# A change to a kernel

A Trainium2 kernel in raw Bass. Each change is traced through the code before it is run; then its result is given, and at the end why.

## The inputs

The reference program's inputs, by name, type and shape:

~~~text
L0_attn_x: float32 [8, 1024, 128]
L0_attn_Qw: float32 [128, 128]
L0_attn_Kw: float32 [128, 128]
L0_attn_Vw: float32 [128, 128]
L0_ffn_Wg: float32 [16, 128]
L0_ffn_bias_corr: float32 [16]
L0_ffn_W1: float32 [16, 64, 128]
L0_ffn_W2: float32 [16, 128, 64]
L0_ffn_Ws1: float32 [128, 128]
L0_ffn_Ws2: float32 [128, 128]
~~~

## The kernel

This version passes the check below. Parts that the changes do not touch are left out, as marked.

~~~python
from contextlib import ExitStack
import concourse.bass as bass
from concourse import mybir
# ... lines 4 to 9 stand in the diff
P = 128
LN_EPS = 1e-5
TOPK_G = 2
TOPK = 4
N_GRP = 4
# ... lines 15 to 35 stand in the diff
        self.sT_done = sem(tag + "sT_done")
        self.sq_done = sem(tag + "sq_done")
        self.glo_done = sem(tag + "glo_done")
# ... lines 39 to 42 left out
class AttentionSems:
    def __init__(self, sem):
        self.stat = sem("a_stat")
        self.var_done = sem("a_var_done")
        self.rstd_done = sem("a_rstd_done")
# ... lines 48 to 64 left out
def macaron_kernel(nc, x, Qw, Kw, Vw, Wg, bias_corr, W1, W2, Ws1, Ws2, out):
    B, S, D = x.shape
    E, I, _ = W1.shape
    NT = B * S // P
    TG = 4
    GT = TG * P
    NG = NT // TG
    F = E * I + Ws1.shape[0]
    NCH = F // P
    NC = E * I // P
    TH = 3
    FT = F // TH
    NU = TG * TH
    XE = F // I
# ... lines 79 to 86 stand in the diff
    x_v = x.rearrange("b (t p) d -> p (b t) d", p=P)
    out_v = out.rearrange("b (t p) d -> p (b t) d", p=P)
    with ExitStack() as ctx:
        def sb(name, shape, dt=F32):
            return ctx.enter_context(nc.sbuf_tensor(name, shape, dt))
        def sem(name):
            return ctx.enter_context(nc.semaphore(name))
        x_sb = sb("x_sb", [P, NT + PADT, D])
# ... lines 95 to 97 left out
        qk_raw = sb("qk_raw", [P, 2, D])
        wg_raw = sb("wg_raw", [E, D])
        w1_hi = sb("w1_hi", [P, NCH, P], F32R)
# ... lines 101 to 108 stand in the diff
        m_lo = sb("m_lo", [P, P], F32R)
        vw = sb("vw", [P, D])
        bias_bc = sb("bias_bc", [P, E])
        ident = sb("ident", [P, P])
        identb = sb("identb", [P, P], BF16)
        maskb = sb("maskb", [P, P], BF16)
# ... lines 115 to 128 stand in the diff
        top1 = sb("top1", [P, TG * N_GRP])
        top2a = sb("top2a", [P, TG * N_GRP])
        top2b = sb("top2b", [P, TG * N_GRP])
        gscore = sb("gscore", [P, TG, N_GRP])
# ... lines 133 to 139 stand in the diff
        wanted = sb("wanted", [P, TG, 8])
# ... lines 141 to 163 stand in the diff
        uT = sb("uT", [P, 2, HQ * P])
        psum = ctx.enter_context(nc.psum_tensor("psum", [P, 8, 512], F32))
        up_ps = [psum[:, 0, :], psum[:, 1, :]]
        sT_ps = [psum[:, 2, :], psum[:, 3, :]]
        o_ps = [psum[:, 4, :], psum[:, 5, :]]
        tr_ps = psum[:, 6, :]
        lg_ps = psum[:, 7, :]
# ... lines 171 to 178 left out
        wt_done, wt_hi, wt_free = sem("wt_done"), sem("wt_hi"), sem("wt_free")
        m_done, m_copied, m_hi_done, m_ready = sem("m_done"), sem("m_copied"), sem("m_hi_done"), sem("m_ready")
        stored = sem("stored")
        FF = [FfnSems(sem, "f0_"), FfnSems(sem, "f1_")]
        AT = AttentionSems(sem)
        def wait(eng, s, value):
            if not (isinstance(value, int) and value <= 0):
                eng.wait_ge(s, value)
        block = ctx.enter_context(nc.Block())
        @block.sync
        def _(sp):
            for g in range(2):
                sp.dma_start(x_sb[:, TG * g:TG * (g + 1), :], x_v[:, TG * g:TG * (g + 1), :]).then_inc(x_in[g], 16)
# ... lines 192 to 194 left out
            for g in range(2, 4):
                sp.dma_start(x_sb[:, TG * g:TG * (g + 1), :], x_v[:, TG * g:TG * (g + 1), :]).then_inc(x_in[g], 16)
            sp.dma_start(x_sb[:, 4 * TG:NT, :], x_v[:, 4 * TG:NT, :]).then_inc(x_rest, 16)
            def store(g):
                sp.wait_ge(FF[1].res_done, g + 1)
                sp.dma_start(out_v[:, bass.ds(g * TG, TG), :], x_sb[:, bass.ds(g * TG, TG), :]).then_inc(stored, 16)
            with sp.Fori(0, NG) as g:
                store(g)
            sp.wait_ge(stored, 16 * NG)
        @block.gpsimd
        def _(pool):
            nc.gpsimd.memset(ident[:], 0.0).then_inc(self_done, 1)
# ... lines 207 to 213 stand in the diff
                                    pattern=[[-1, P]], channel_multiplier=1).then_inc(const_done, 1)
            nc.gpsimd.affine_select(out=maskb[:], in_=maskb[:], compare_op=ALU.is_ge, fill=MASKED, base=0,
                                    pattern=[[-1, P]], channel_multiplier=1).then_inc(const_done, 1)
# ... lines 217 to 231 stand in the diff
                                            ALU.subtract).then_inc(F.glo_done, 1)
                def body(i, last):
                    for u in range(UN):
                        g = i * UN + u
                        for c in range(NCH):
                            j = u * NCH + c
# ... lines 238 to 251 stand in the diff
                with pool.Fori(1, NG // UN - 1) as i:
                    body(i, False)
                body(NG // UN - 1, True)
            ffn(FF[0])
            with pool.Fori(0, B + 1) as n:
                inv_std(AT, n, QT)
            ffn(FF[1])
        @block.scalar
        def _(sc):
            copy = lambda o, i, scale=1.0: nc.scalar.activation(o, i, ACT.Copy, scale=scale)
            sc.dma_start(w2_raw[:, 0:NC, :].rearrange("h c (j i) -> h (c j) i", i=I),
                         W2.rearrange("e h i -> h e i")).then_inc(w2_in, 16)
            sc.dma_start(w2_raw[:, NC, :], Ws2).then_inc(w2_in, 16)
            sc.dma_start(wg_raw[:], Wg).then_inc(small_in, 16)
            sc.dma_start(bias_bc[:], bias_corr.rearrange("(a e) -> a e", a=1).broadcast_to([P, E])).then_inc(small_in, 16)
            sc.dma_start(qk_raw[:, 0, :], Qw).then_inc(small_in, 16)
            sc.dma_start(qk_raw[:, 1, :], Kw).then_inc(small_in, 16)
            sc.dma_start(vw[:], Vw).then_inc(small_in, 16)
            sc.wait_ge(const_done, 5)
            copy(identb[:], ident[:]).then_inc(m_copied, 1)
            for w in range(5):
                sc.wait_ge(wt_done, w + 1)
                src = up_ps[w % 2]
                if w < 2:
                    copy(w1_hi[:, 4 * w:4 * w + 4, :].rearrange("p c n -> p (c n)"), src).then_inc(wt_hi, 1)
                elif w < 4:
                    copy(w2_hi[:, 4 * (w - 2):4 * (w - 2) + 4, :].rearrange("p c n -> p (c n)"), src).then_inc(wt_hi, 1)
                else:
                    copy(w1_hi[:, NC, :], src[:, 0:P])
# ... lines 281 to 299 stand in the diff
                    wait(sc, F.oTr_done, g)
                    copy(oT[:], o_ps[u]).then_inc(F.oT_copied, 1)
                def square(m, j):
                    sc.wait_ge(F.sT_done, m + 1)
                    wait(sc, F.down_done, m + 1 - RING)
                    nc.scalar.activation(g_hi[:, j % RING, :], sT_ps[j % 2], ACT.Square)
                    nc.scalar.activation(g_f[:, j % RING, :], sT_ps[j % 2], ACT.Square).then_inc(F.sq_done, 1)
                def body(i, first, last):
                    for u in range(UN):
                        g = i * UN + u
                        for c in range(NCH):
                            j = u * NCH + c
                            if c == 0 and not (first and u == 0):
                                oT_copy(g - 1, 1 - u)
                            if not (last and j + AHEAD >= UN * NCH):
# ... lines 315 to 326 stand in the diff
                with sc.Fori(1, NG // UN - 1) as i:
                    body(i, False, False)
                body(NG // UN - 1, False, True)
                oT_copy(NG - 1, (NG - 1) % UN)
            def attention():
                A = AT
                def z_hi_copy(b, u, half):
                    sc.wait_ge(A.t_done, 2 * b + half + 1)
                    copy(z_hi[:, u, half * 512:half * 512 + 512], misc_ps).then_inc(A.zhi_done, 1)
                def q_hi_copy(b, u, half):
                    sc.wait_ge(A.q_done, 2 * b + half + 1)
                    copy(q_hi[:, u, half * 512:half * 512 + 512], misc_ps).then_inc(A.qhi_done, 1)
                def uT_copy(b, half):
                    sc.wait_ge(A.u_done, 2 * b + half + 1)
                    wait(sc, A.out_done, 2 * (b - 1) + half + 1)
                    copy(uT[:, half, :], u_ps).then_inc(A.uT_done, 1)
                def exp(b, t, u):
                    m = QT * b + t
                    sc.wait_ge(A.max_done, m + 1)
                    wait(sc, A.tp_done, m + 1 - PR)
                    w = (t + 1) * P
                    nc.scalar.activation(prob[:, t % PR, 0:w], sc_ps[t % 2][:, 0:w], ACT.Exp, bias=nmax[:, u, t:t + 1],
                                         accum_out=rsum[:, u, t:t + 1]).then_inc(A.exp_done, 1)
                def pT_copy(b, t):
                    m = QT * b + t
                    half, q0 = t // HQ, (t % HQ) * P
                    sc.wait_ge(A.tp_done, m + 1)
                    if t % HQ == 0:
                        wait(sc, A.u_done, 2 * (b - 1) + half + 1)
                    copy(pT[half][:, 0:t + 1, q0:q0 + P],
# ... lines 357 to 383 left out
                with sc.Fori(1, B // UN) as i:
                    body(i, False)
                pT_copy(B - 1, QT - 2)
                uT_copy(B - 1, 0)
                pT_copy(B - 1, QT - 1)
                uT_copy(B - 1, 1)
            ffn(FF[0])
            attention()
            ffn(FF[1])
        @block.vector
        def _(v):
            tt = nc.vector.tensor_tensor
            f32 = lambda ap: ap.bitcast(F32)
            v.wait_ge(const_done, 5)
            nc.vector.memset(cand[:, :, E:E + 4], ABSENT).then_inc(FF[0].stat, 1)
            nc.vector.memset(wanted[:, :, 4:8], ABSENT).then_inc(FF[0].stat, 1)
            n_const = 2
            v.wait_ge(FF[0].stat, n_const)
            def lo_parts(w):
                v.wait_ge(wt_hi, w + 1)
                src = up_ps[w % 2]
                if w < 2:
                    cs = slice(4 * w, 4 * w + 4)
                    flat = lambda a: a[:, cs, :].rearrange("p c n -> p (c n)")
                    tt(flat(w1_lo), src, f32(flat(w1_hi)), ALU.subtract).then_inc(wt_free, 1)
                elif w < 4:
                    cs = slice(4 * (w - 2), 4 * (w - 2) + 4)
                    flat = lambda a: a[:, cs, :].rearrange("p c n -> p (c n)")
                    tt(flat(w2_lo), src, f32(flat(w2_hi)), ALU.subtract).then_inc(wt_free, 1)
# ... lines 413 to 420 stand in the diff
                for t in range(tiles):
                    nc.vector.bn_stats(bn[:, t, :], x_sb[:, bass.ds(tile0 + t, 1), :].rearrange("p t d -> p (t d)")).then_inc(S_.stat, 1)
            def norm_mean(S_, n, tiles, base):
                v.wait_ge(S_.stat, base + n * (2 * tiles) + tiles)
                carry()
                for t in range(tiles):
                    nc.vector.bn_aggr(mv[:, t, :], bn[:, t, :]).then_inc(S_.stat, 1)
            def norm_eps(S_, n, tiles, base):
                v.wait_ge(S_.stat, base + (n + 1) * (2 * tiles))
                nc.vector.tensor_scalar(mv[:, 0:tiles, 1], mv[:, 0:tiles, 1], LN_EPS, None, ALU.add).then_inc(S_.var_done, 1)
            def norm_apply(S_, n, tile0, tiles, dst, done):
                v.wait_ge(S_.rstd_done, n + 1)
                for t in range(tiles):
                    ins = nc.vector.tensor_scalar(dst[:, t, :], x_sb[:, bass.ds(tile0 + t, 1), :].rearrange("p t d -> p (t d)"),
                                                  mv[:, t, 0:1], rstd[:, t:t + 1], ALU.subtract, ALU.mult)
                ins.then_inc(done, 1)
# ... lines 437 to 526 stand in the diff
                        v.wait_ge(F.scw_done, g + 1)
                        wait(v, F.sT_done, NCH * (g - 1))
                    v.wait_ge(F.up_done, NU * g + j + 1)
                    e = FT // I
                    wide = lambda a: a.rearrange("p (e i) -> p e i", i=I)
                    nc.vector.scalar_tensor_tensor(
                        wide(s_sb[:, u, t, third * FT:(third + 1) * FT]), wide(up_ps[j % 2][:, 0:FT]), 0.0,
                        scw[:, u, t, third * e:(third + 1) * e].unsqueeze(2).to_broadcast([P, e, I]),
                        ALU.max, ALU.mult).then_inc(F.s_done, 1)
                def residual(g):
                    v.wait_ge(F.oTr_done, g + 1)
                    xs = x_sb[:, bass.ds(g * TG, TG), :].rearrange("p t d -> p (t d)")
                    nc.vector.scalar_tensor_tensor(xs, tr_ps, 0.5, xs, ALU.mult, ALU.add).then_inc(F.res_done, 1)
                def body(i, first, last):
                    for u in range(UN):
                        g = i * UN + u
                        for j in range(NU):
                            if not (last and u == UN - 1):
# ... lines 545 to 585 stand in the diff
                    v.wait_ge(m_hi_done, 1)
                    tt(m_lo[:], m_f[:], f32(m_hi[:]), ALU.subtract).then_inc(m_ready, 1)
                body(0, True, False)
                with v.Fori(1, NG // UN - 1) as i:
                    body(i, False, False)
                body(NG // UN - 1, False, True)
                residual(NG - 1)
            def attention():
                A = AT
                def z_lo_part(b, u, half):
                    v.wait_ge(A.zhi_done, 2 * b + half + 1)
                    cs = slice(half * 512, half * 512 + 512)
                    tt(z_lo[:, u, cs], misc_ps, f32(z_hi[:, u, cs]), ALU.subtract).then_inc(A.zlo_done, 1)
                def q_lo_part(b, u, half):
                    v.wait_ge(A.qhi_done, 2 * b + half + 1)
                    cs = slice(half * 512, half * 512 + 512)
                    tt(q_lo[:, u, cs], misc_ps, f32(q_hi[:, u, cs]), ALU.subtract).then_inc(A.qlo_done, 1)
# ... lines 603 to 606 left out
                def norm(b, u):
                    wait(v, A.u_done, 2 * (b - 1))
                    norm_stats(A, b, b * QT, QT)
                    norm_mean(A, b, QT, 0)
                    norm_eps(A, b, QT, 0)
                    norm_apply(A, b, b * QT, QT, zn[:, u], A.zn_done)
                def finish(b, u, half):
                    v.wait_ge(A.exp_done, QT * b + HQ * (half + 1))
                    nc.vector.reciprocal(rinv[:, half, :], rsum[:, u, half * HQ:(half + 1) * HQ]).then_inc(A.rinv_done, 1)
                    v.wait_ge(A.rinv_done, 2 * b + half + 1)
                    v.wait_ge(A.out_done, 2 * b + half + 1)
                    for t in range(HQ):
                        xs = x_sb[:, bass.ds(b * QT + half * HQ + t, 1), :].rearrange("p t d -> p (t d)")
                        ins = nc.vector.scalar_tensor_tensor(xs, misc_ps[:, t * P:(t + 1) * P], rinv[:, half, t:t + 1], xs,
# ... lines 621 to 654 left out
            ffn(FF[1], 1)
        @block.tensor
        def _(pe):
            mm = nc.tensor.matmul
            def split3(out_, l_hi, l_lo, r_hi, r_lo, start=True, stop=True):
                mm(out_, l_hi, r_hi, start=start, stop=False)
                mm(out_, l_hi, r_lo, start=False, stop=False)
                return mm(out_, l_lo, r_hi, start=False, stop=stop)
            pe.wait_ge(const_done, 5)
            pe.wait_ge(w1_in, 32)
            for w in range(6):
                dst = up_ps[w % 2]
# ... lines 667 to 670 left out
                if w >= 2:
                    pe.wait_ge(wt_hi, w - 1)
                    pe.wait_ge(wt_free, w - 1)
# ... lines 674 to 679 left out
                else:
                    srcs = []
                    nc.tensor.transpose(dst[:, 0:E], wg_raw[:], ident[0:E, 0:E]).then_inc(wt_done, 1)
                for c, src in enumerate(srcs):
                    ins = nc.tensor.transpose(dst[:, c * P:(c + 1) * P], src, ident[:])
                if srcs:
                    ins.then_inc(wt_done, 1)
# ... lines 687 to 709 stand in the diff
                    if j == 0:
                        pe.wait_ge(F.xlo_done, g + 1)
                    wait(pe, F.s_done, NU * g + j - 1)
                    ts, fs = slice(t * P, (t + 1) * P), slice(third * FT, (third + 1) * FT)
                    split3(up_ps[j % 2][:, 0:FT], x_hi[:, u, ts], x_lo[:, u, ts],
                           w1_hi[:].rearrange("p c n -> p (c n)")[:, fs],
                           w1_lo[:].rearrange("p c n -> p (c n)")[:, fs]).then_inc(F.up_done, 1)
                def s_transpose(g, c, m, j, u):
                    pe.wait_ge(F.s_done, NU * g + TG * (c // (FT // P) + 1))
                    wait(pe, F.sq_done, m - 1)
                    for t in range(TG):
                        ins = nc.tensor.transpose(sT_ps[j % 2][:, t * P:(t + 1) * P], s_sb[:, u, t, c * P:(c + 1) * P], ident[:])
                    ins.then_inc(F.sT_done, 1)
                def down(g, c, m, j, u):
                    pe.wait_ge(F.glo_done, m + 1)
                    if c == 0:
# ... lines 726 to 734 stand in the diff
                    ins.then_inc(F.oTr_done, 1)
                def body(i, first, last):
                    for u in range(UN):
                        g = i * UN + u
                        for c in range(NCH):
                            j = u * NCH + c
                            m = i * (UN * NCH) + j
                            if j + AHEAD < UN * NCH:
# ... lines 743 to 761 stand in the diff
                    s_transpose(0, c, c, c, 0)
                body(0, True, False)
# ... lines 764 to 770 stand in the diff
                    if half == 0:
                        pe.wait_ge(A.zn_done, b + 1)
                        wait(pe, A.fin_done, 2 * (b - 1))
                        wait(pe, A.qlo_done, 2 * b)
                    else:
                        pe.wait_ge(A.zlo_done, 2 * b + 1)
                    for t in range(HQ):
                        ins = nc.tensor.transpose(misc_ps[:, t * P:(t + 1) * P], zn[:, u, half * HQ + t, :], ident[:])
                    ins.then_inc(A.t_done, 1)
                def q_product(b, u, half):
# ... lines 781 to 784 left out
                    cs = slice(half * 512, half * 512 + 512)
                    split3(misc_ps, m_hi[:], m_lo[:], z_hi[:, u, cs], z_lo[:, u, cs]).then_inc(A.q_done, 1)
                def score(b, t, u):
                    if t % HQ == 0:
                        pe.wait_ge(A.qlo_done, 2 * b + t // HQ + 1)
                    wait(pe, A.exp_done, QT * b + t - 1)
                    dst = sc_ps[t % 2]
                    w = (t + 1) * P
                    qs = slice(t * P, (t + 1) * P)
                    for c0 in range(0, w, 512):
                        c1 = min(c0 + 512, w)
                        ins = split3(dst[:, c0:c1], q_hi[:, u, qs], q_lo[:, u, qs], z_hi[:, u, c0:c1], z_lo[:, u, c0:c1],
                                     stop=(c1 < w))
                    mm(dst[:, t * P:w], identb[:], maskb[:], start=False, stop=True).then_inc(A.sc_done, 1)
                def prob_transpose(b, t):
                    m = QT * b + t
                    pe.wait_ge(A.exp_done, m + 1)
                    wait(pe, A.pT_done, m)
                    for k in range(t + 1):
                        ins = nc.tensor.transpose(tp_ps[:, k * P:(k + 1) * P], prob[:, t % PR, k * P:(k + 1) * P], ident[:])
                    ins.then_inc(A.tp_done, 1)
                def mix(b, u, half, k0, k1):
                    last = (half + 1) * HQ
# ... lines 808 to 810 left out
                    for k in range(k0, k1):
                        q0 = max(0, k - half * HQ) * P
                        ins = mm(u_ps[:, q0:], zn[:, u, k, :], pT[half][:, k, q0:], start=(k == 0), stop=(k == last - 1))
                    if k1 == last:
                        ins.then_inc(A.u_done, 1)
                def values(b, half):
# ... lines 817 to 821 left out
                    for t in range(HQ):
                        ins = mm(misc_ps[:, t * P:(t + 1) * P], uT[:, half, t * P:(t + 1) * P], vw[:], start=True, stop=True)
# ... lines 824 to 887 left out
~~~

## The check

Each version is built for the chip and then run in the instruction-level simulator with its race detector on. The run must end, and the outputs must be finite and agree with the reference within bounds. A version can fail by a data race, a semaphore race, a deadlock, NaN or inf, wrong values, a read of memory that it has not written, or a refusal by the build. The simulator fills memory that was never written with NaN and refuses most reads of bytes that still belong to an earlier tile. The race detector takes semaphore waits and drains, with what follows from them, as order. Queue order serves between TensorE's matmuls and transposes, except in the row-tile case below; on another engine it does not order a compute instruction's write after an earlier compute instruction's read, whatever the distance. It also counts as data races, when nothing orders them, two engines on one PSUM bank and 32-partition quadrant, reads included; two matmuls from different row tiles of one tiling mode into one bank and quadrant; and two Pool instructions in which different Q7 cores both read or both write the same 16 partitions, the cores being counted from each operand's start partition. A wait on an engine's compute instruction covers its earlier compute instructions. Most reads of SBUF or PSUM bytes last written under another tensor's name are refused, padding included.

## Change 1, to the kernel above

~~~diff
--- before.py
+++ after.py
@@ -4,6 +4,7 @@
 F32 = mybir.dt.float32
 F32R = mybir.dt.float32r
 BF16 = mybir.dt.bfloat16
+I32 = mybir.dt.int32
 ALU = mybir.AluOpType
 ACT = mybir.ActivationFunctionType
 AX = mybir.AxisListType
@@ -15,21 +16,25 @@
 ROUTE_SCALE = 2.5
 ROUTE_EPS = 1e-20
 ABSENT = -3.0e38
-PICKED = 3.0e38
+PICKED = 3.4028234663852886e38
+RSQRT_GUESS = 0x5f3759df
 MASKED = -1.0e30
 class FfnSems:
     def __init__(self, sem, tag):
         self.stat = sem(tag + "stat")
         self.var_done = sem(tag + "var_done")
         self.rstd_done = sem(tag + "rstd_done")
+        self.shift_done = sem(tag + "shift_done")
         self.xn_done = sem(tag + "xn_done")
         self.xnT_done = sem(tag + "xnT_done")
+        self.xf_done = sem(tag + "xf_done")
         self.xhi_done = sem(tag + "xhi_done")
         self.xlo_done = sem(tag + "xlo_done")
         self.lg_done = sem(tag + "lg_done")
         self.sig_done = sem(tag + "sig_done")
         self.route = sem(tag + "route")
-        self.cw_done = sem(tag + "cw_done")
+        self.wsum_done = sem(tag + "wsum_done")
+        self.norm_done = sem(tag + "norm_done")
         self.scw_done = sem(tag + "scw_done")
         self.up_done = sem(tag + "up_done")
         self.s_done = sem(tag + "s_done")
@@ -79,8 +84,8 @@
     QT = S // P
     EG = E // N_GRP
     UN = 2
-    AHEAD = 2
-    RING = 3
+    AHEAD = 3
+    RING = 6
     PR = 4
     PADT = QT
     assert D == P and Ws1.shape[0] == P and (NCH * UN) % RING == 0 and NG % UN == 0 and FT % P == 0
@@ -101,8 +106,7 @@
         w1_lo = sb("w1_lo", [P, NCH, P], F32R)
         w2_hi = sb("w2_hi", [P, NCH, D], F32R)
         w2_lo = sb("w2_lo", [P, NCH, D], F32R)
-        wg_hi = sb("wg_hi", [P, E], F32R)
-        wg_lo = sb("wg_lo", [P, E], F32R)
+        wgT = sb("wgT", [P, E])
         qkT = sb("qkT", [P, 2, P])
         m_hi = sb("m_hi", [P, P], F32R)
         m_f = sb("m_f", [P, P])
@@ -115,14 +119,19 @@
         earlier = sb("earlier", [P, TG, N_GRP, N_GRP])
         tick = sb("tick", [P, 1])
         neg_half = sb("neg_half", [P, QT])
-        half = sb("half", [P, TG, E])
         bn = sb("bn", [P, QT, 6])
         mv = sb("mv", [P, QT, 2])
         rstd = sb("rstd", [P, QT])
-        xn = sb("xn", [P, UN, TG, D])
+        shift = sb("shift", [P, TG])
+        xn = sb("xn", [P, TG, D])
+        x_f = sb("x_f", [P, GT])
         x_hi = sb("x_hi", [P, UN, GT], F32R)
         x_lo = sb("x_lo", [P, UN, GT], F32R)
-        scores = sb("scores", [P, TG, E])
+        scores = sb("scores", [P, UN, TG, E])
+        inv = sb("inv", [P, TG, E])
+        inv_u = sb("inv_u", [P, TG, E])
+        inv_w = sb("inv_w", [P, TG, E])
+        root = sb("root", [P, TG, E])
         choice = sb("choice", [P, TG, E])
         pair_hi = sb("pair_hi", [P, TG * N_GRP, 2])
         pair_lo = sb("pair_lo", [P, TG * N_GRP, 2])
@@ -133,7 +142,6 @@
         beats = sb("beats", [P, TG, N_GRP, N_GRP])
         beats_eq = sb("beats_eq", [P, TG, N_GRP, N_GRP])
         grank = sb("grank", [P, TG, N_GRP])
-        gmask = sb("gmask", [P, TG, N_GRP])
         masked = sb("masked", [P, TG, E])
         cand = sb("cand", [P, TG, E + 4])
         top8 = sb("top8", [P, TG, 8])
@@ -141,23 +149,25 @@
         marked = sb("marked", [P, TG, E + 4])
         chosen = sb("chosen", [P, TG, E])
         wsum = sb("wsum", [P, TG])
-        wrec = sb("wrec", [P, TG])
-        cw = sb("cw", [P, TG, E])
+        chosen_root = sb("chosen_root", [P, TG, E])
+        wroot = sb("wroot", [P, TG])
         scw = sb("scw", [P, UN, TG, XE])
         s_sb = sb("s_sb", [P, UN, TG, F])
-        g_f = sb("g_f", [P, RING, GT])
-        g_hi = sb("g_hi", [P, RING, GT], F32R)
-        g_lo = sb("g_lo", [P, RING, GT], F32R)
+        shared = sb("shared", [P, PR * S])
+        shared_r = sb("shared_r", [P, 2 * RING * GT], F32R)
+        g_f = shared[:, 0:RING * GT].rearrange("p (r n) -> p r n", r=RING)
+        g_hi = shared_r[:, 0:RING * GT].rearrange("p (r n) -> p r n", r=RING)
+        g_lo = shared_r[:, RING * GT:].rearrange("p (r n) -> p r n", r=RING)
         oT = sb("oT", [P, GT])
         zn = sb("zn", [P, UN, QT, D])
         z_hi = sb("z_hi", [P, UN, S], F32R)
         z_lo = sb("z_lo", [P, UN, S], F32R)
-        q_hi = sb("q_hi", [P, UN, S], F32R)
-        q_lo = sb("q_lo", [P, UN, S], F32R)
+        q_hi = shared_r[:, 0:UN * S].rearrange("p (u n) -> p u n", u=UN)
+        q_lo = shared_r[:, UN * S:2 * UN * S].rearrange("p (u n) -> p u n", u=UN)
         nmax = sb("nmax", [P, UN, QT])
         rsum = sb("rsum", [P, UN, QT])
         rinv = sb("rinv", [P, 2, QT // 2])
-        prob = sb("prob", [P, PR, S])
+        prob = shared[:].rearrange("p (r n) -> p r n", r=PR)
         HQ = QT // 2
         pT = [w_raw[:, 0:HQ * HQ * P].rearrange("p (k q) -> p k q", k=HQ),
               s_sb[:, 1].rearrange("p t f -> p (t f)")[:, 0:QT * HQ * P].rearrange("p (k q) -> p k q", k=QT)]
@@ -207,7 +217,6 @@
             nc.gpsimd.memset(maskb[:], 0.0).then_inc(self_done, 1)
             nc.gpsimd.memset(earlier[:], 1.0).then_inc(self_done, 1)
             nc.gpsimd.memset(neg_half[:], -0.5)
-            nc.gpsimd.memset(half[:], 0.5)
             nc.gpsimd.memset(scw[:], 1.0).then_inc(const_done, 1)
             pool.wait_ge(self_done, 3)
             nc.gpsimd.affine_select(out=ident[:], in_=ident[:], compare_op=ALU.not_equal, fill=1.0, base=0,
@@ -217,15 +226,17 @@
             nc.gpsimd.affine_select(out=earlier[:], in_=earlier[:], compare_op=ALU.is_gt, fill=0.0, base=0,
                                     pattern=[[0, TG], [1, N_GRP], [-1, N_GRP]], channel_multiplier=0).then_inc(const_done, 1)
             nc.gpsimd.memset(x_sb[:, NT:NT + PADT, :], 0.0).then_inc(const_done, 1)
-            def inv_std(S_, n, tiles):
+            def inv_std(S_, n, tiles, readers=None):
                 pool.wait_ge(S_.var_done, n + 1)
+                if readers:
+                    wait(pool, readers, n)
                 nc.gpsimd.tensor_tensor(rstd[:, 0:tiles], mv[:, 0:tiles, 1], neg_half[:, 0:tiles],
                                         ALU.pow).then_inc(S_.rstd_done, 1)
             def ffn(F):
-                def root(g, u):
-                    pool.wait_ge(F.cw_done, g + 1)
-                    wait(pool, F.s_done, NU * (g - 1))
-                    nc.gpsimd.tensor_tensor(scw[:, u, :, 0:E], cw[:], half[:], ALU.pow).then_inc(F.scw_done, 1)
+                def norm_root(g):
+                    pool.wait_ge(F.wsum_done, g + 1)
+                    wait(pool, F.scw_done, g)
+                    nc.gpsimd.tensor_tensor(wroot[:], wsum[:], neg_half[:, 0:TG], ALU.pow).then_inc(F.norm_done, 1)
                 def lo_part(m, j):
                     pool.wait_ge(F.sq_done, m + 1)
                     nc.gpsimd.tensor_tensor(g_lo[:, j % RING, :], g_f[:, j % RING, :], g_hi[:, j % RING, :].bitcast(F32),
@@ -238,14 +249,14 @@
                             if not (last and j + AHEAD >= UN * NCH):
                                 lo_part(i * (UN * NCH) + j + AHEAD, (j + AHEAD) % (UN * NCH))
                             if c == 2 and not last:
-                                inv_std(F, g + 3, TG)
+                                inv_std(F, g + 3, TG, F.xn_done)
                             if c == 7 and not last:
-                                root(g + 2, u)
+                                norm_root(g + 2)
                 inv_std(F, 0, TG)
-                inv_std(F, 1, TG)
-                root(0, 0)
-                root(1, 1)
-                inv_std(F, 2, TG)
+                inv_std(F, 1, TG, F.xn_done)
+                norm_root(0)
+                inv_std(F, 2, TG, F.xn_done)
+                norm_root(1)
                 for m in range(AHEAD):
                     lo_part(m, m)
                 body(0, False)
@@ -281,19 +292,32 @@
                     copy(w2_hi[:, NC, :], src[:, P:2 * P])
                     copy(qkT[:].rearrange("p c n -> p (c n)"), src[:, 2 * P:4 * P]).then_inc(wt_hi, 1)
             sc.wait_ge(wt_done, 6)
-            copy(wg_hi[:], up_ps[1][:, 0:E]).then_inc(wt_hi, 1)
+            copy(wgT[:], up_ps[1][:, 0:E]).then_inc(wt_hi, 1)
             sc.wait_ge(m_done, 1)
             copy(m_f[:], sT_ps[0][:, 0:P], scale=float(D) ** -0.5).then_inc(m_copied, 1)
             sc.wait_ge(m_copied, 2)
             copy(m_hi[:], m_f[:]).then_inc(m_hi_done, 1)
             def ffn(F):
+                def normalise(g):
+                    sc.wait_ge(F.shift_done, g + 1)
+                    wait(sc, F.xnT_done, g)
+                    for t in range(TG):
+                        ins = nc.scalar.activation(xn[:, t, :], x_sb[:, bass.ds(g * TG + t, 1), :].rearrange("p t d -> p (t d)"),
+                                                   ACT.Identity, bias=shift[:, t:t + 1], scale=rstd[:, t:t + 1])
+                    ins.then_inc(F.xn_done, 1)
+                def x_copy(g):
+                    sc.wait_ge(F.xnT_done, g + 1)
+                    wait(sc, F.xlo_done, g)
+                    wait(sc, F.lg_done, g)
+                    copy(x_f[:], tr_ps).then_inc(F.xf_done, 1)
                 def x_hi_copy(g, u):
-                    sc.wait_ge(F.xnT_done, g + 1)
-                    copy(x_hi[:, u, :], tr_ps).then_inc(F.xhi_done, 1)
-                def sigmoid(g):
+                    sc.wait_ge(F.xf_done, g + 1)
+                    wait(sc, F.up_done, NU * (g - 1))
+                    copy(x_hi[:, u, :], x_f[:]).then_inc(F.xhi_done, 1)
+                def sigmoid(g, u):
                     sc.wait_ge(F.lg_done, g + 1)
-                    wait(sc, F.cw_done, g)
-                    nc.scalar.activation(scores[:].rearrange("p t e -> p (t e)"), lg_ps[:, 0:TG * E],
+                    wait(sc, F.scw_done, g - 1)
+                    nc.scalar.activation(scores[:, u].rearrange("p t e -> p (t e)"), lg_ps[:, 0:TG * E],
                                          ACT.Sigmoid).then_inc(F.sig_done, 1)
                 def oT_copy(g, u):
                     sc.wait_ge(F.down_done, NCH * (g + 1))
@@ -315,12 +339,18 @@
                                 square(i * (UN * NCH) + j + AHEAD, (j + AHEAD) % (UN * NCH))
                             if c == 0 and not last:
                                 x_hi_copy(g + 2, u)
-                            if c == 2 and not last:
-                                sigmoid(g + 2)
-                x_hi_copy(0, 0)
-                sigmoid(0)
-                x_hi_copy(1, 1)
-                sigmoid(1)
+                            if c == 4 and not last:
+                                normalise(g + 3)
+                            if c == 6 and not last:
+                                x_copy(g + 3)
+                            if c == 8 and not last:
+                                sigmoid(g + 3, 1 - u)
+                for g in range(3):
+                    normalise(g)
+                    x_copy(g)
+                    if g < 2:
+                        x_hi_copy(g, g)
+                    sigmoid(g, g % UN)
                 for m in range(AHEAD):
                     square(m, m)
                 body(0, True, False)
@@ -413,8 +443,6 @@
                 elif w == 4:
                     tt(w1_lo[:, NC, :], src[:, 0:P], f32(w1_hi[:, NC, :]), ALU.subtract)
                     tt(w2_lo[:, NC, :], src[:, P:2 * P], f32(w2_hi[:, NC, :]), ALU.subtract).then_inc(wt_free, 1)
-                else:
-                    tt(wg_lo[:], src[:, 0:E], f32(wg_hi[:]), ALU.subtract).then_inc(wt_free, 1)
             def carry():
                 nc.vector.memset(tick[:], 0.0)
             def norm_stats(S_, n, tile0, tiles):
@@ -437,90 +465,115 @@
             F0 = FF[0]
             def ffn(F, phase):
                 base = n_const if phase == 0 else 0
-                R_AT = (0, 3, 8, 12, 15, 20, 25, 29)
-                N_ROUTE = 30
-                def norm(g, u):
+                STEPS = (2, 7, 4, 6, 4, 4, 5, 5, 1, 0)
+                N_ROUTE = sum(STEPS)
+                def norm_shift(g):
+                    v.wait_ge(F.rstd_done, g + 1)
+                    wait(v, F.xn_done, g)
+                    nc.vector.scalar_tensor_tensor(shift[:], mv[:, 0:TG, 0], -1.0, rstd[:, 0:TG],
+                                                   ALU.mult, ALU.mult).then_inc(F.shift_done, 1)
+                def norm(g):
                     norm_stats(F, g, g * TG, TG)
+                    wait(v, F.shift_done, g)
                     norm_mean(F, g, TG, base)
                     norm_eps(F, g, TG, base)
-                    norm_apply(F, g, g * TG, TG, xn[:, u], F.xn_done)
+                    norm_shift(g)
                 def x_lo_part(g, u):
                     v.wait_ge(F.xhi_done, g + 1)
-                    tt(x_lo[:, u, :], tr_ps, f32(x_hi[:, u, :]), ALU.subtract).then_inc(F.xlo_done, 1)
-                def route(g, part):
-                    at = [g * N_ROUTE, R_AT[part]]
+                    tt(x_lo[:, u, :], x_f[:], f32(x_hi[:, u, :]), ALU.subtract).then_inc(F.xlo_done, 1)
+                def route(g, u, part):
+                    at = [g * N_ROUTE, sum(STEPS[:part])]
+                    score = scores[:, u]
                     def do(ins):
                         ins.then_inc(F.route, 1)
                         at[1] += 1
                     def settled():
                         v.wait_ge(F.route, at[0] + at[1])
+                    newton = (lambda: do(nc.vector.scalar_tensor_tensor(inv_u[:], inv[:], -0.5, score, ALU.mult, ALU.mult)),
+                              lambda: do(tt(inv_w[:], inv_u[:], inv[:], ALU.mult)),
+                              lambda: do(nc.vector.scalar_tensor_tensor(inv[:], inv_w[:], 1.5, inv[:], ALU.add, ALU.mult)))
                     if part == 0:
                         v.wait_ge(F.sig_done, g + 1)
-                        do(tt(choice[:], scores[:], bias_bc[:].unsqueeze(1).to_broadcast([P, TG, E]), ALU.add))
+                        wait(v, F.scw_done, g)
+                        do(tt(choice[:], score, bias_bc[:].unsqueeze(1).to_broadcast([P, TG, E]), ALU.add))
+                        do(nc.vector.tensor_scalar(inv[:].bitcast(I32), score.bitcast(I32), -0.5, float(RSQRT_GUESS), ALU.mult, ALU.add))
+                    if part == 1:
                         settled()
                         ch = choice[:].rearrange("p t (g e) -> p (t g) e", e=EG)
                         do(tt(pair_hi[:], ch[:, :, 0:2], ch[:, :, 2:4], ALU.max))
                         do(tt(pair_lo[:], ch[:, :, 0:2], ch[:, :, 2:4], ALU.min))
-                    if part == 1:
+                        newton[0]()
                         settled()
                         do(tt(top1[:], pair_hi[:, :, 0], pair_hi[:, :, 1], ALU.max))
                         do(tt(top2a[:], pair_hi[:, :, 0], pair_hi[:, :, 1], ALU.min))
                         do(tt(top2b[:], pair_lo[:, :, 0], pair_lo[:, :, 1], ALU.max))
+                        newton[1]()
+                    if part == 2:
                         settled()
                         do(tt(top2a[:], top2a[:], top2b[:], ALU.max))
+                        newton[2]()
                         settled()
                         do(tt(gscore[:].rearrange("p t g -> p (t g)"), top1[:], top2a[:], ALU.add))
-                    if part == 2:
+                        newton[0]()
+                    if part == 3:
                         settled()
                         gj = gscore[:].unsqueeze(2).to_broadcast([P, TG, N_GRP, N_GRP])
                         gg = gscore[:].unsqueeze(3).to_broadcast([P, TG, N_GRP, N_GRP])
+                        do(tt(beats_eq[:], gj, gg, ALU.is_equal))
                         do(tt(beats[:], gj, gg, ALU.is_gt))
-                        do(tt(beats_eq[:], gj, gg, ALU.is_equal))
+                        newton[1]()
                         settled()
                         do(tt(beats_eq[:], beats_eq[:], earlier[:], ALU.mult))
+                        newton[2]()
                         settled()
                         do(tt(beats[:], beats[:], beats_eq[:], ALU.add))
-                    if part == 3:
+                    if part == 4:
                         settled()
                         do(nc.vector.tensor_reduce(grank[:].rearrange("p t g -> p (t g)"),
                                                    beats[:].rearrange("p t g j -> p (t g) j"), AX.X, ALU.add))
-                        settled()
-                        do(nc.vector.tensor_scalar(gmask[:], grank[:], TOPK_G - 0.5, None, ALU.is_lt))
-                        settled()
-                        do(tt(masked[:].rearrange("p t (g e) -> p (t g) e", e=EG), choice[:].rearrange("p t (g e) -> p (t g) e", e=EG),
-                              gmask[:].rearrange("p t g -> p (t g)").unsqueeze(2).to_broadcast([P, TG * N_GRP, EG]), ALU.mult))
-                    if part == 4:
+                        newton[0]()
+                        settled()
+                        do(nc.vector.scalar_tensor_tensor(
+                            masked[:].rearrange("p t (g e) -> p (t g) e", e=EG),
+                            grank[:].rearrange("p t g -> p (t g)").unsqueeze(2).to_broadcast([P, TG * N_GRP, EG]), TOPK_G - 0.5,
+                            choice[:].rearrange("p t (g e) -> p (t g) e", e=EG), ALU.is_lt, ALU.mult))
+                        newton[1]()
+                    if part == 5:
                         settled()
                         do(nc.vector.tensor_scalar(cand[:, :, 0:E], masked[:], 0.0, None, ALU.add))
+                        newton[2]()
                         settled()
                         carry()
-                        for t in range(TG):
+                        for t in range(2):
                             do(nc.vector.max(top8[:, t, :], cand[:, t, 0:E]))
-                    if part == 5:
+                    if part == 6:
+                        carry()
+                        for t in range(2, TG):
+                            do(nc.vector.max(top8[:, t, :], cand[:, t, 0:E]))
+                        do(tt(root[:], score, inv[:], ALU.mult))
                         settled()
                         do(nc.vector.tensor_copy(wanted[:, :, 0:TOPK], top8[:, :, 0:TOPK]))
                         settled()
                         carry()
-                        for t in range(TG):
+                        do(nc.vector.match_replace(marked[:, 0, :], wanted[:, 0, :], cand[:, 0, :], PICKED))
+                    if part == 7:
+                        for t in range(1, TG):
                             do(nc.vector.match_replace(marked[:, t, :], wanted[:, t, :], cand[:, t, :], PICKED))
-                    if part == 6:
-                        settled()
-                        do(tt(chosen[:], marked[:, :, 0:E], cand[:, :, 0:E], ALU.not_equal))
-                        settled()
-                        do(tt(chosen[:], chosen[:], scores[:], ALU.mult))
+                        settled()
+                        do(nc.vector.scalar_tensor_tensor(chosen[:], marked[:, :, 0:E], PICKED, score, ALU.is_ge, ALU.mult))
+                        do(nc.vector.scalar_tensor_tensor(chosen_root[:], marked[:, :, 0:E], PICKED, root[:], ALU.is_ge, ALU.mult))
+                    if part == 8:
                         settled()
                         do(nc.vector.tensor_reduce(wsum[:], chosen[:], AX.X, ALU.add))
                         settled()
-                        do(nc.vector.tensor_scalar(wsum[:], wsum[:], ROUTE_EPS, None, ALU.add))
-                    if part == 7:
-                        settled()
-                        do(nc.vector.reciprocal(wrec[:], wsum[:]))
-                        settled()
-                        wait(v, F.scw_done, g)
-                        nc.vector.scalar_tensor_tensor(cw[:], chosen[:], ROUTE_SCALE,
-                                                       wrec[:].unsqueeze(2).to_broadcast([P, TG, E]),
-                                                       ALU.mult, ALU.mult).then_inc(F.cw_done, 1)
-                    assert at[1] == (R_AT + (N_ROUTE,))[part + 1]
+                        nc.vector.tensor_scalar(wsum[:], wsum[:], ROUTE_EPS, 1.0 / ROUTE_SCALE,
+                                                ALU.add, ALU.mult).then_inc(F.wsum_done, 1)
+                    if part == 9:
+                        v.wait_ge(F.norm_done, g + 1)
+                        wait(v, F.s_done, NU * (g - 1))
+                        tt(scw[:, u, :, 0:E], chosen_root[:], wroot[:].unsqueeze(2).to_broadcast([P, TG, E]),
+                           ALU.mult).then_inc(F.scw_done, 1)
+                    assert at[1] == sum(STEPS[:part + 1])
                 def gate(g, j, u):
                     third, t = divmod(j, TG)
                     if j == 0:
@@ -545,41 +598,44 @@
                                 gate(g + 1, j, 1 - u)
                             if not last:
                                 if j == 0:
+                                    x_lo_part(g + 2, u)
                                     if phase == 0 and first:
                                         v.wait_ge(x_in[3] if u == 0 else x_rest, 16)
                                     norm_stats(F, g + 3, (g + 3) * TG, TG)
                                 if j == 1:
-                                    x_lo_part(g + 2, u)
+                                    wait(v, F.shift_done, g + 3)
                                     norm_mean(F, g + 3, TG, base)
                                 if j == 2:
                                     norm_eps(F, g + 3, TG, base)
-                                if 3 <= j <= 10:
-                                    route(g + 2, j - 3)
+                                if j == 4:
+                                    norm_shift(g + 3)
+                                if 1 <= j <= 9:
+                                    route(g + 2, u, j - 1)
                                 if j == 11:
-                                    norm_apply(F, g + 3, (g + 3) * TG, TG, xn[:, 1 - u], F.xn_done)
+                                    route(g + 2, u, 9)
                             if j == 6 and not (first and u == 0):
                                 residual(g - 1)
                 if phase == 0:
                     v.wait_ge(x_in[0], 16)
                 else:
                     v.wait_ge(AT.fin_done, 2 * B)
-                norm(0, 0)
+                norm(0)
                 if phase == 0:
                     v.wait_ge(x_in[1], 16)
-                norm(1, 1)
+                norm(1)
                 if phase == 0:
-                    for w in range(6):
+                    for w in range(5):
                         lo_parts(w)
                     v.wait_ge(small_in, 16 * 5)
                 x_lo_part(0, 0)
-                for part in range(8):
-                    route(0, part)
+                for part in range(10):
+                    route(0, 0, part)
                 x_lo_part(1, 1)
-                for part in range(8):
-                    route(1, part)
                 if phase == 0:
                     v.wait_ge(x_in[2], 16)
-                norm(2, 0)
+                norm(2)
+                for part in range(10):
+                    route(1, 1, part)
                 for j in range(NU):
                     gate(0, j, 0)
                 if phase == 0:
@@ -687,23 +743,21 @@
             pe.wait_ge(wt_hi, 5)
             mm(sT_ps[0][:, 0:P], qkT[:, 0, :], qkT[:, 1, :], start=True, stop=True).then_inc(m_done, 1)
             pe.wait_ge(wt_hi, 6)
-            pe.wait_ge(wt_free, 6)
+            pe.wait_ge(wt_free, 5)
             pe.wait_ge(m_copied, 2)
             def ffn(F):
-                def xn_transpose(g, u):
+                def xn_transpose(g):
                     pe.wait_ge(F.xn_done, g + 1)
-                    if isinstance(g, int) and g == 1:
-                        pe.wait_ge(F.xlo_done, 1)
+                    wait(pe, F.xf_done, g)
                     wait(pe, F.res_done, g - 3)
                     for t in range(TG):
-                        ins = nc.tensor.transpose(tr_ps[:, t * P:(t + 1) * P], xn[:, u, t, :], ident[:])
+                        ins = nc.tensor.transpose(tr_ps[:, t * P:(t + 1) * P], xn[:, t, :], ident[:])
                     ins.then_inc(F.xnT_done, 1)
-                def logits(g, u):
-                    pe.wait_ge(F.xlo_done, g + 1)
+                def logits(g):
+                    pe.wait_ge(F.xf_done, g + 1)
                     wait(pe, F.sig_done, g)
                     for t in range(TG):
-                        ts = slice(t * P, (t + 1) * P)
-                        ins = split3(lg_ps[:, t * E:(t + 1) * E], x_hi[:, u, ts], x_lo[:, u, ts], wg_hi[:], wg_lo[:])
+                        ins = mm(lg_ps[:, t * E:(t + 1) * E], x_f[:, t * P:(t + 1) * P], wgT[:], start=True, stop=True)
                     ins.then_inc(F.lg_done, 1)
                 def up(g, j, u):
                     third, t = divmod(j, TG)
@@ -726,9 +780,9 @@
                         wait(pe, F.oT_copied, g - 1)
                     split3(o_ps[u], w2_hi[:, c, :], w2_lo[:, c, :], g_hi[:, j % RING, :], g_lo[:, j % RING, :],
                            start=(c == 0), stop=(c == NCH - 1)).then_inc(F.down_done, 1)
-                def o_transpose(g, xlo):
+                def o_transpose(g, copied):
                     pe.wait_ge(F.oT_copied, g + 1)
-                    pe.wait_ge(F.xlo_done, xlo)
+                    pe.wait_ge(F.xf_done, copied)
                     wait(pe, F.res_done, g)
                     for t in range(TG):
                         ins = nc.tensor.transpose(tr_ps[:, t * P:(t + 1) * P], oT[:, t * P:(t + 1) * P], ident[:])
@@ -743,19 +797,19 @@
                                 s_transpose(g + (c + AHEAD) // NCH, (c + AHEAD) % NCH, m + AHEAD, j + AHEAD, (j + AHEAD) // NCH)
                             elif not last:
                                 s_transpose(g + 1, (c + AHEAD) % NCH, m + AHEAD, (j + AHEAD) % (UN * NCH), 0)
-                            if c == 0 and not last:
-                                xn_transpose(g + 2, u)
-                            if c == 2 and not last:
-                                logits(g + 2, u)
+                            if c == 6 and not last:
+                                xn_transpose(g + 3)
+                            if c == 8 and not last:
+                                logits(g + 3)
                             if c == 4 and not (first and u == 0):
-                                o_transpose(g - 1, NG if last else g + 3)
+                                o_transpose(g - 1, NG + 1 if last else g + 3)
                             if not (last and u == UN - 1):
                                 for n in range(NU * c // NCH, NU * (c + 1) // NCH):
                                     up(g + 1, n, 1 - u)
                             down(g, c, m, j, u)
-                for g in range(2):
-                    xn_transpose(g, g)
-                    logits(g, g)
+                for g in range(3):
+                    xn_transpose(g)
+                    logits(g)
                 for n in range(NU):
                     up(0, n, 0)
                 for c in range(AHEAD):
@@ -764,7 +818,7 @@
                 with pe.Fori(1, NG // UN - 1) as i:
                     body(i, False, False)
                 body(NG // UN - 1, False, True)
-                o_transpose(NG - 1, NG)
+                o_transpose(NG - 1, NG + 1)
             def attention():
                 A = AT
                 def z_transpose(b, u, half):
~~~

### Trace

1. Diff hunks in order.
 - Constants: `I32`, `PICKED` = fp32 max, `RSQRT_GUESS`.
 - Semaphores: adds `shift_done`, `xf_done`, `wsum_done`, `norm_done`; drops `cw_done`.
 - `AHEAD` 2 to 3, `RING` 3 to 6.
 - Buffers: `wgT` replaces `wg_hi`/`wg_lo`; `half`, `gmask`, `wrec`, `cw` go; `shift`, `x_f`, `inv*`, `root`, `chosen_root`, `wroot` come; `xn` becomes single, `scores` double; `g_*`, `q_*`, `prob` become views of `shared` and `shared_r`.
 - Pool: `inv_std` gains `readers`; `norm_root` replaces `root`; the prologue is reordered.
 - Scalar: gains `normalise` and `x_copy`; `x_hi_copy` and `sigmoid` are changed; the prologue covers three groups.
 - Vector: loses the `wg_lo` part; gains `norm_shift`; `route` has ten parts with Newton steps; the prologue is `norm(0)`, `norm(1)`, `lo_parts`, then routing.
 - Tensor: `wt_free` wait 6 to 5; fp32 `logits` from `x_f`; transposes of xn run one group further ahead.

2. Sizes. The code's `512` halves give HQ = 4, QT = 8, S = 1024, and the five weight rounds give NCH = 9, NU = 12. `shared` holds 4*1024 = 4096 elements, and `g_f` takes 6*512 = 3072 of them. `shared_r` holds 2*6*512 = 6144, and q_hi plus q_lo take 4096. Before, these took 18432 + 16384 + 16384 = 51200 bytes per partition; now they take 16384 + 24576 = 40960. Space shrinks here, and 18 % 6 == 0 keeps the assert true.

3. Does the build assert on STEPS hold? Part 0 has 2 increments. Part 1 has 3 + 4 = 7. Part 2 has 2 + 2 = 4. Part 3 has 3 + 2 + 1 = 6. Part 4 has 2 + 2 = 4. Part 5 has 2 + 2 = 4. Part 6 has 2 + 1 + 1 + 1 = 5. Part 7 has 3 + 2 = 5. Part 8 has 1, since the last op increments `wsum_done`. Part 9 has 0. All match the tuple.

4. Newton arithmetic: `inv_u` = -0.5*y*s, `inv_w` = -0.5*s*y*y, then `(inv_w + 1.5) * inv`. Three rounds run (parts 1-2, 2-4, 4-5), and `settled()` stands between each producer and its consumer. The integer guess goes through fp32, which loses only low bits of a guess. `root` = s*inv = sqrt(s), and wroot = (wsum/2.5)^-0.5, so `scw` equals the former sqrt(2.5*s/wsum). The values are consistent.

5. Are the new operands legal? `activation` Identity with `[P,1]` bias and scale is an ordinary ACTIVATE form. Pool operands are all in SBUF. The fp32 logits write 4-byte PSUM through TensorE. Nothing points to a refusal.

6. Startup on Vector, phase 0. It runs `norm(0)`: stats, mean, eps (`var_done` = 1), then `norm_shift(0)` with `v.wait_ge(F.rstd_done, 1)`. Pool runs `inv_std(F, 0, TG)` without readers, so `rstd_done` = 1. Vector then increments `shift_done` to 1. `norm(1)` follows: stats, `wait(v, F.shift_done, 1)`, which is met, then mean and eps, so `var_done` = 2. `norm_shift(1)` waits for `rstd_done` >= 2 and also for `xn_done` >= 1.

7. Who makes `rstd_done` = 2? Pool's `inv_std(F, 1, TG, F.xn_done)` executes `wait(pool, readers, 1)`, that is `xn_done` >= 1, before its `pow`. Both Vector and Pool now need one increment of `FF[0].xn_done`.

8. Who increments `FF[0].xn_done`? The diff removes `norm_apply(F, ..., F.xn_done)` from Vector's ffn. The only increment left is `ins.then_inc(F.xn_done, 1)` in Scalar's `normalise`. It is first issued by `normalise(0)` inside `ffn(FF[0])`, which is called after Scalar's whole weight loop and after `sc.wait_ge(wt_done, 6)`, `m_done` and `m_copied`.

9. Can Scalar reach that call? Its loop waits `sc.wait_ge(wt_done, w + 1)` for w = 0..4. Rounds 0 and 1 on TensorE pass the `if w >= 2` test without waiting, so `wt_done` can reach 2 and Scalar can raise `wt_hi` to 2. Scalar's w = 2 needs `wt_done` >= 3. TensorE at w = 2 first executes `pe.wait_ge(wt_hi, 1)`, which is met, and `pe.wait_ge(wt_free, 1)`.

10. Who increments `wt_free`? Only `lo_parts` on Vector does. In the new Vector prologue it is called as `for w in range(5): lo_parts(w)`, after `norm(1)` has returned. Vector is held inside `norm(1)` at `norm_shift(1)`, so `wt_free` stays 0.

11. Closing the chain: Vector in `norm_shift(1)` waits for Pool's second `rstd_done`. Pool waits for `xn_done` 1 from Scalar. Scalar waits for `wt_done` 3 from TensorE. TensorE waits for `wt_free` 1 from Vector. The cycle is complete. Could the partly omitted TensorE lines break it? The left-out lines around `if w >= 2` could only add waits ahead of the printed `wt_free` wait, and that wait precedes the round's transposes. The old prologue escaped because `norm_apply` ran on Vector itself, and `inv_std(F, 1, TG)` did not wait for Scalar.

12. Is there an earlier race among the instructions that do run? `norm_mean` for group 1 overwrites `mv` after `shift_done` 1. That increment follows `rstd_done` 1, so Pool's read is over too. The `bn` rewrite by `norm_stats(1)` follows `bn_aggr(0)`, which the `norm_eps` wait on `stat` covers. Weight rounds 0 and 1 use separate banks, `up_ps[0]` and `up_ps[1]`. No conflict appears before the stall.

13. Remaining places, briefly. `norm_root` rewrites `wroot` behind `scw_done` >= g, and part 9 reads it behind `norm_done` >= g + 1. `scores[:, u]` is refilled behind `scw_done` >= g - 1, matching its two slots. `x_f` is refilled behind `xlo_done` and `lg_done`. In the steady loop, Pool's `norm_root` at c = 7 needs Vector's j = 9, which needs `up` 9. TensorE issues that at c = 7 before `down(g, 7)`, so no second cycle shows there. For the shared storage, attention starts on Vector after `residual(NG - 1)`, which follows every `down` of the first phase.

14. Weighing: the startup cycle involves four in-order streams, does not depend on timing, and is met before any output is written. No race or refusal was found ahead of it. The forecast is a deadlock in the first prologue, with Vector stopped in `norm(1)` before `lo_parts(0)`.

Verdict before the run: it deadlocks (chance of passing: 2 in 100).

### Result

The version deadlocked.

~~~text
DeadlockException: Deadlock detected!
simulate(): machine quiescent with 27 timeline(s) still parked — deadlock:
  core 0 I-103: parked on SemWait { wait: SyncWait { sync_type: semaphore, id: 122, ant_name: Some("f0_xn_done"), wait_mode: sem_ge_imm, wait_value: Some(1), wait_reg: None }, receive_overhead_ns: 35 }
  core 0 I-1838: parked on SemWait { wait: SyncWait { sync_type: semaphore, id: 120, ant_name: Some("f0_rstd_done"), wait_mode: sem_ge_imm, wait_value: Some(2), wait_reg: None }, receive_overhead_ns: 11 }
  core 0 I-4271: parked on SemWait { wait: SyncWait { sync_type: semaphore, id: 112, ant_name: Some("wt_free"), wait_mode: sem_ge_imm, wait_value: Some(1), wait_reg: None }, receive_overhead_ns: 29 }
  core 0 I-526: parked on SemWait { wait: SyncWait { sync_type: semaphore, id: 110, ant_name: Some("wt_done"), wait_mode: sem_ge_imm, wait_value: Some(3), wait_reg: None }, receive_overhead_ns: 8 }
[cut]
~~~

## Trying a fix

Step 11 found this cycle. The printed parks match it: `f0_xn_done` at 1, `f0_rstd_done` at 2, `wt_free` at 1, `wt_done` at 3; the rest of the message is cut. The repair must run `lo_parts` before `norm(1)`, keeping the guard on `rstd` that `readers` supplies.

~~~diff
--- before.py
+++ after.py
@@ -622,9 +622,9 @@
                 norm(0)
                 if phase == 0:
+                    for w in range(5):
+                        lo_parts(w)
                     v.wait_ge(x_in[1], 16)
                 norm(1)
                 if phase == 0:
-                    for w in range(5):
-                        lo_parts(w)
                     v.wait_ge(small_in, 16 * 5)
                 x_lo_part(0, 0)
~~~

With `norm(0)` finished and five `lo_parts` run, `wt_free` reaches 5, Scalar enters `ffn` and `normalise(0)` raises `xn_done` to 1. Pool then supplies `rstd_done` 2 for `norm_shift(1)`. Group 2 follows likewise: `normalise(1)` needs only `shift_done` 2 and `xnT_done` 1. No count or buffer changes, since `lo_parts` touches neither `mv` nor `stat`. The remaining risk is a race or wrong value in the new routing or shared storage, which the early stall hid. Chance of passing: 85 in 100.

The patched version failed with a data race.

~~~text
RaceCondition: Single-core race (core 0)
WRITE(tick) without proper synchronization with prior op WRITE(tick) which is DVE instruction #57, but this WRITE is only synchronized with DVE instructions through #56.
Prior Instruction I-1891 : DVE Memset wait:S[f0_route]>=25 out=[dt.float32@tick_set:[[1, 128], [1, 1]]] mode=Const constant=0 
Current Instruction I-1894 : DVE Memset out=[dt.float32@tick_set:[[1, 128], [1, 1]]] mode=Const constant=0 
~~~

### A second try, on top of the first

The first fault is gone: Vector now reaches routing, and a data race that the stall hid shows. The message names two writes of `tick` on Vector. The prior memset waits for `f0_route` >= 25. Parts 0 to 4 make 2 + 7 + 4 + 6 + 4 = 23 increments, and the `cand` write and `newton[2]` in part 5 make 25, so that memset is part 5's `carry()`. Two `max` instructions follow, then part 6 opens with another `carry()` and no `settled()`, so nothing orders its write after the first. The change split one four-tile loop and added that call. Only this one may go: part 6's later `carry()` and `norm_mean`'s each follow a wait covering the earlier `tick` write. The opening call follows no new wait, and part 5's `settled()` already orders `cand` for all four `max` reads, so removing it suffices.

~~~diff
--- before.py
+++ after.py
@@ -548,5 +548,4 @@
                             do(nc.vector.max(top8[:, t, :], cand[:, t, 0:E]))
                     if part == 6:
-                        carry()
                         for t in range(2, TG):
                             do(nc.vector.max(top8[:, t, :], cand[:, t, 0:E]))
~~~

Part 6's remaining `carry()` follows a `settled()` that counts both later `max` writes and `root`, all after part 5's memset, so the two `tick` writes are ordered. `carry()` raises no semaphore, so STEPS still holds: part 6 makes 2 + 1 + 1 + 1 = 5 increments. `root` reads `inv` behind part 5's `settled()`. Space is unchanged. What remains is a further hidden race in the steady loop or the shared buffers, or a wrong value; a recount found none. Chance of passing: 84 in 100.

The patched version passed the check.

The run confirms both patches together: the order of the first and the removed `carry()`. No chip ran it. Both cure; all that is given up is the place of group 1's norm ahead of `lo_parts` in Vector's stream. "The repair must run `lo_parts` before `norm(1)`" is too strong: ahead of `norm_shift(1)` would break the ring. "Only this one may go" is unshown: other calls are ordered, not proven necessary. "Split one four-tile loop": the `match_replace` loop was split too.

## Why change 1 failed

Each engine's stream waits in order, as the code lays it out, so a wait whose increment lies behind another engine's setup loop can be met only if that loop can finish first. In the passing kernel `norm_apply` raised `xn_done` on Vector itself, and Pool's `inv_std` waited only for `var_done`, so preparing group 1 did not need Scalar.

The second fault has the check's rule: the detector takes waits and drains as order, and two writes of `tick` on Vector need one between them that covers the earlier write. Before the change, one `carry()`, behind a `settled()`, served all four `max` instructions. Both writes store 0.0 and no printed line reads `tick`, so this race could change no value in the printed code; the second patch takes out a write that was not needed.

A chip would hang on the first fault too: no increment can meet the waits, and the Trainium skill's page "Debugging Trainium Hangs" names an unsatisfiable set of semaphore waits as a cause. A chip was not run.

The trace in hindsight. Steps 7 to 11 decided the deadlock, and they hold. One detail is false: step 4 places the second Newton round in parts 2-4, but `newton[0]` stands in part 2 and `newton[1]` and `newton[2]` in part 3, so it is parts 2-3. The slip does not touch the verdict. Step 11 touched left-out TensorE lines, and the result confirms that they do not break the ring. The trace named no second fault: step 3 counted the increments of part 6 but did not ask what orders its first `carry()`, which raises none. That race lay behind the stall, so step 12 did not reach it. The pass of the patched version leaves step 13's steady loop and shared storage without a reported fault; it says nothing about a chip.

To carry over. When work that raises a semaphore moves to another engine, and other engines gain waits on it, find where the new producer first issues it and check that nothing ahead of it in that stream, such as a setup loop, depends on what the waiting engines do only after those waits. Then trace past the stall: where a loop is split, check that a helper write repeated for the second half has a wait or a drain covering the first, or leave it out where it is not needed.
